# A change to a kernel

A Trainium2 kernel in raw Bass. Each change is traced through the code before it is run; then its result is given, and at the end why.

## The inputs

From the reference program:

~~~python
kernel_name = 'mk_adaln_d1_jaxref_r2_789f65'
~~~

The reference program's inputs, by name, type and shape:

~~~text
L0_attn_x: float32 [4, 2048, 512]
L0_attn_W_in: float32 [512, 1024]
L0_attn_conv_w: float32 [512, 1, 3]
L0_attn_W_B: float32 [512, 16]
L0_attn_W_C: float32 [512, 16]
L0_attn_W_delta: float32 [512, 512]
L0_attn_delta_base: float32 [512]
L0_attn_W_tau: float32 [512, 512]
L0_attn_A_log: float32 [512, 16]
L0_attn_W_out: float32 [512, 512]
L0_ffn_gate_W: float32 [512, 8]
L0_ffn_W1: float32 [8, 512, 256]
L0_ffn_b1: float32 [8, 256]
L0_ffn_W2: float32 [8, 256, 512]
L0_ffn_b2: float32 [8, 512]
L0_ffn_Ws1: float32 [512, 256]
L0_ffn_bs1: float32 [256]
L0_ffn_Ws2: float32 [256, 512]
L0_ffn_bs2: float32 [512]
L0_ffn_route_scale: float32 []
L0_c: float32 [4, 512]
L0_wmod: float32 [512, 3072]
~~~

## The kernel

This version passes the check below. Parts that the changes do not touch are left out, as marked.

~~~python
from contextlib import ExitStack
import numpy as np
import concourse.bass as bass
from concourse import mybir
ALU = mybir.AluOpType
ACT = mybir.ActivationFunctionType
F32 = mybir.dt.float32
BF16 = mybir.dt.bfloat16
AX_X = mybir.AxisListType.X
P = 128
BANK = 512
LN_EPS = 1e-5
DA_EPS = float(np.float32(1e-6))
DELTA_HI = 1e18
INV_GUARD = 1e-18
NO_SCORE = 3e38
Y_CAP = 1e9
def adaln_mamba_moe(nc, x, W_val, W_gate, taps, W_BC, W_deltaT, delta_base, W_tau, A_log, W_out, gate_W, W1, b1, W2, b2,
                    route_scale, cT, wmod, ident, onehot, out):
    NB, L, D = x.shape
    G = D // P
    N = A_log.shape[1]
    T = BANK
    TPB = T // P
    TB = 2 * T
    NQ = NB * L // T
    NK = NQ // 2
    NU = NK * G
    NC = NU * N
    QPB = L // T
    E = gate_W.shape[1]
    EX = E + 1
    HID = W1.shape[3]
    HT = HID // P
    MODS = wmod.shape[1] // D
    M_SA, M_CA, M_GA, M_SB, M_CB, M_GB = range(6)
    WIN = 2 * N
    BROW = 64
    AW = 3 * G
    AWB = 3
    HB = 6
    EXPERTS = (E,) + tuple(range(E))
    GROUPS = ((0, 1, 2), (3, 4, 5), (6, 7, 8))
    x_flat = x.rearrange("b l d -> (b l) d")
    out_flat = out.rearrange("b l d -> (b l) d")
    def dram(name, shape, dt=F32):
        return nc.dram_tensor(name, shape, dt).ap()
# ... lines 48 to 51 left out
    b2g_d = dram("b2_scaled", [NB, EX, D])
    c_d = dram("c_rows", [NK, N, TB])
    b_d = dram("b_parts", [NK, 3, N, TB], BF16)
    delta_d = dram("delta_rows", [NK, G, P, TB])
    u_d = dram("u_rows", [NK, G, P, TB])
    gate_d = dram("gate_rows", [NK, G, P, TB])
    gy_d = dram("gated_y", [NK, G, P, TB])
    h_d = dram("h_residual", [NQ, P, G, T])
    g_d = dram("expert_gates", [NQ, EX, T])
    with ExitStack() as ctx:
        ctx.enter_context(nc.allow_non_contiguous_dma(reason="tables and slices of blocks"))
        def sb(name, shape, dt=F32):
            return ctx.enter_context(nc.sbuf_tensor(name, shape, dt))
        def sem(name):
            return ctx.enter_context(nc.semaphore(name))
        def ge(eng, s, value):
            if value > 0:
                eng.wait_ge(s, value)
        ps = ctx.enter_context(nc.psum_tensor("ps", [P, 8, BANK], F32))
        JOB_BANK, JOB_BANKS, X_BANK = 0, 4, 4
# ... lines 72 to 76 left out
        inv_kappa = sb("inv_kappa", [P, N, G])
        coef = sb("coef", [P, N, G])
        delta_lo = sb("delta_lo", [P, G])
        tau_bias = sb("tau_bias", [P, G])
        consts = sb("consts", [P, 2])
        minus_one = sb("minus_one", [P, 1])
        modc = sb("modc", [P, MODS * G, NB])
        tapc = sb("tapc", [P, 3, G])
        vhalo = sb("vhalo", [P, G, 2 * NQ])
        b1_sb = sb("b1_sb", [P, EX * HT])
        b2g = sb("b2g", [EX, D])
        gw_sb = sb("gw_sb", [P, G, E])
        rs_sb = sb("rs_sb", [P, 1])
        wbc_sb = sb("wbc_sb", [P, G, 2 * N])
        dga = sb("dga", [P, G, P])
        delta = sb("delta", [P, 2, TB])
        nrd = sb("nrd", [P, 2, TB])
        us = sb("us", [P, 2, TB])
        gy = sb("gy", [P, TB])
        Cb = sb("Cb", [P, 2, TB])
        Brow = sb("Brow", [BROW + 3 * N, TB], BF16)
        inv = sb("inv", [P, 6, TB])
        th = sb("th", [P, 3, TB])
        abar = sb("abar", [P, 4, TB])
        hs = sb("hs", [P, 2, TB])
        ysum = sb("ysum", [P, TB])
        carry = sb("carry", [P, G, N])
        xa = sb("xa", [P, TPB, D])
        hT = sb("hT", [P, G * T])
        uu = sb("uu", [P, G, T])
        bc_sb = sb("bc_sb", [3 * N, 3 * T // 2])
        aw = sb("aw", [P, AWB, G * P])
        statsA = sb("statsA", [P, TPB, 6])
        momA = sb("momA", [P, TPB, 2])
        rstdA = sb("rstdA", [P, TPB, 2])
        x1 = sb("x1", [P, TPB, D])
        xn = sb("xn", [P, TPB, D])
        hf = sb("hf", [P, G, T])
        hid = sb("hid", [P, HB - 2, HT, T])
        w1r = sb("w1r", [P, 2, G, HID])
        w2r = sb("w2r", [P, 3, HT, D])
        gbc = sb("gbc", [P, 2, T])
        statsF = sb("statsF", [P, TPB, 6])
        momF = sb("momF", [P, TPB, 2])
        rstdF = sb("rstdF", [P, TPB, 2])
        sco = sb("sco", [P, TPB, E])
        best = sb("best", [P, TPB, E])
# ... lines 124 to 127 left out
        def flat(ap):
            return ap.rearrange("p a b -> p (a b)")
# ... lines 130 to 140 left out
        def hidden(p):
            i = p % HB
            return xn[:, 2 * (i - 3):2 * (i - 3) + 2, :] if i in (3, 4) else hid[:, i if i < 3 else 3]
        def col(b, m, g):
            return modc[:, m * G + g, b:b + 1]
        wmod_h = [inv[:].rearrange("p s t -> p (s t)")[:, 0:2 * G * D], abar[:].rearrange("p s t -> p (s t)"), hidf[:, 0:2 * G * D]]
        wdT = flat(x1[:]).rearrange("p (k n) -> p k n", k=G)
        wtau = flat(xn[:]).rearrange("p (k n) -> p k n", k=G)
        wdt = hf
        wval = flat(uu[:])
        halo = gy[:, 0:G * 2 * NQ].rearrange("p (g i) -> p g i", g=G)
        hx = hs[:, 0, 0:D]
        mrow = w2r[:].rearrange("p e h d -> p (e h) d")
        signs = w1r[:, 0].rearrange("p k h -> p (k h)").rearrange("p (m d) -> p m d", m=2)
# ... lines 155 to 161 left out
        NH = 2 * NQ
# ... lines 163 to 172 left out
        LOADS = 9
        with nc.Block() as block:
            @block.sync
            def _(sp):
# ... lines 177 to 197 left out
                sp.dma_start(gw_sb[:], gate_W.rearrange(kp, p=P)).then_inc(ld, 16)
                sp.dma_start(rs_sb[:], route_scale.partition_broadcast(P)).then_inc(ld, 16)
                sp.dma_start(wbc_sb[:], W_BC.rearrange(kp, p=P)).then_inc(ld, 16)
                sp.wait_ge(rows_v, 2)
# ... lines 202 to 208 left out
            def _(act):
                act.wait_ge(ld_c, 32)
                nc.scalar.activation(csilu, cs, ACT.Silu).then_inc(silu_done, 1)
                for g in range(G):
                    ins = nc.scalar.activation(absA[:, :, g], alog[:, g, :], ACT.Exp)
                ins.then_inc(a_done, 1)
                act.wait_ge(halo_c, 1)
                act.wait_ge(halo_v, 2)
                nc.scalar.activation(hspread[:, 0:1], hmom[:, 1:2], ACT.Sqrt, bias=consts[0:NH, 0:1]).then_inc(halo_sq, 1)
                act.wait_ge(wdt_mm, 1)
                for i in range(G):
                    nc.scalar.activation(wdt[:, i, :], ps[:, i, :], ACT.Identity).then_inc(wdt_ev, 1)
# ... lines 221 to 261 left out
            def _(dve):
                v = nc.vector
                count = [0]
                def done(ins):
                    count[0] += 1
                    ins.then_inc(setup_v, 1)
# ... lines 268 to 277 left out
                dve.wait_ge(mod_mm, 1)
                for m, add in enumerate((0.0, 1.0, 0.0, 0.0, 1.0, 0.0)):
                    done(v.tensor_scalar(mrow[0:NB, m, :], ps[0:NB, m, :], add, None, ALU.add))
                dve.wait_ge(setup_v, 6)
                for i, m in enumerate((M_GA, M_GB)):
# ... lines 283 to 285 left out
                for i in range(2):
                    done(v.tensor_scalar(signs[0:NB, i, :], signs[0:NB, i, :], -1.0, None, ALU.add))
                    done(v.tensor_scalar(mags[0:NB, i, :], mags[0:NB, i, :], 0.25, None, ALU.max))
                dve.wait_ge(setup_v, 14)
# ... lines 290 to 311 left out
                n = 4
                for step_, (m, op) in enumerate(((M_CA, ALU.mult), (M_SA, ALU.add))):
                    if step_:
                        dve.wait_ge(halo_v, n)
                    for g in range(G):
                        for side in range(2):
                            dst = halo[:, g, side * NQ:(side + 1) * NQ].rearrange("p (b r) -> p b r", r=QPB)
                            src = ps[:, 6, g * NH + side * NQ:g * NH + (side + 1) * NQ].rearrange("p (b r) -> p b r", r=QPB)
                            v.tensor_tensor(dst, dst if step_ else src,
                                            modc[:, m * G + g, :].unsqueeze(2).broadcast_to([P, NB, QPB]), op).then_inc(halo_v, 1)
                            n += 1
# ... lines 323 to 325 left out
                dve.wait_ge(base_mm, 1)
                done(v.tensor_copy(tau_bias[:], ps[:, 5, 0:G]))
                assert n + 1 == 5 + 4 * G
                dve.wait_ge(halo_val, 1)
                dve.wait_ge(ld, 16 * LOADS)
                for side in range(2):
                    done(v.tensor_tensor(vhalo[:, :, side * NQ:(side + 1) * NQ],
                                         ps[:, 6, 0:G * NH].rearrange("p (g i) -> p g i", g=G)[:, :, side * NQ:(side + 1) * NQ],
                                         tapc[:, 2 * side, :].unsqueeze(2).broadcast_to([P, G, NQ]), ALU.mult))
                dve.wait_ge(setup_v, count[0])
        u_ld = [sem("unit_loaded_0"), sem("unit_loaded_1")]
        C_ld = [sem("C_loaded_0"), sem("C_loaded_1")]
        B_ld = [sem("B_loaded_0"), sem("B_loaded_1")]
        nr_ln, nr_exp, nr_product, nr_minus, nrd_done = (
            sem("nrd_ln"), sem("nrd_exp"), sem("nrd_product"), sem("nrd_minus"), sem("nrd_done"))
        us_ld = [sem("u_loaded_0"), sem("u_loaded_1")]
        gate_ld, gy_st = sem("gate_loaded"), sem("gated_y_stored")
        sq_done, ln_done, inv_done, th_done, abar_done = (
            sem("square_done"), sem("ln_done"), sem("inverse_done"), sem("tanh_done"), sem("abar_done"))
        thinv_done, hC_done = sem("tanh_times_inverse_done"), sem("hC_done")
        B_ready, uB_done, p1_done, pw_done, bu_done, scan_done = (
            sem("B_ready"), sem("uB_done"), sem("abar_plus_1_done"), sem("weighted_done"), sem("bu_done"), sem("scan_done"))
        y_added, y_gated, carry_done = sem("y_added"), sem("y_gated"), sem("carry_done")
        ax_ld, a_stat, a_sqrt, a_rstd, a_xn = (
            sem("a_x_loaded"), sem("a_stats"), sem("a_sqrt"), sem("a_rstd"), sem("a_normalized"))
        tap_left, conv_done, b_split = sem("tap_left"), sem("conv_done"), sem("b_split")
        aw_ld = [sem(f"a_weight_{i}_loaded") for i in range(AWB)]
        mm_t, mm_gate, mm_val, mm_p, mm_bc = sem("mm_t"), sem("mm_gate"), sem("mm_val"), sem("mm_p"), sem("mm_bc")
        ev_t, ev_gate, ev_val, ev_p, ev_bc = sem("ev_t"), sem("ev_gate"), sem("ev_val"), sem("ev_p"), sem("ev_bc")
        silu_u, silu_g = sem("silu_u"), sem("silu_gate")
        a_abs, a_exp, a_relu, a_w, a_t, a_corr, a_ln, a_log1p, delta_done = (
            sem("a_abs"), sem("a_exp"), sem("a_relu"), sem("a_one_plus"), sem("a_rounded"), sem("a_correction"), sem("a_ln"), sem("a_log1p"),
            sem("delta_done"))
        st_gate, st_c, st_b, st_h, st_delta, st_u = (
            sem("gate_stored"), sem("c_stored"), sem("b_stored"), sem("h_stored"), sem("delta_stored"), sem("u_stored"))
        h_ld, gy_ld, wo_ld, b2_ld, g_st = (
            sem("h_loaded"), sem("gated_y_loaded"), sem("w_out_loaded"), sem("b2_loaded"), sem("gates_stored"))
        x1_ld, out_st = [sem(f"x1_tile_{i}_loaded") for i in range(TPB)], [sem(f"out_tile_{i}_stored") for i in range(TPB)]
        gb_ld = [sem("gate_rows_loaded_0"), sem("gate_rows_loaded_1")]
        w1_ld = [sem("w1_loaded_0"), sem("w1_loaded_1")]
        w2_ld = [sem(f"w2_loaded_{i}") for i in range(3)]
        mm_out, mm_t2, mm_log, mm_gT, mm_w1, mm_w2 = (
            sem("mm_out"), sem("mm_t2"), sem("mm_log"), sem("mm_gT"), sem("mm_w1"), sem("mm_w2"))
        ev_out, ev_t2, ev_log, ev_gT, ev_w1, ev_w2 = (
            sem("ev_out"), sem("ev_t2"), sem("ev_log"), sem("ev_gT"), sem("ev_w1"), sem("ev_w2"))
        f_dga, f_stat, f_sqrt, f_rstd, f_xn, f_top, f_gates, gelu_done, gated_hid = (
            sem("f_diagonal"), sem("f_stats"), sem("f_sqrt"), sem("f_rstd"), sem("f_normalized"), sem("f_top_steps"),
            sem("f_gates"), sem("gelu_done"), sem("gated_hidden"))
        NF = 6
        NS = len(stage)
        fold_ld, fold_st = [sem(f"fold_loaded_{i}") for i in range(NS)], [sem(f"fold_stored_{i}") for i in range(NS)]
        fold_rows, fold_done, fold_b2, fold_b2st = sem("fold_rows"), sem("fold_done"), sem("fold_b2"), sem("fold_b2_stored")
        def fold_src(i):
            b, j = divmod(i, NF)
            if j == 0:
                return W_out, woutg_d[b], G
            lo, hi = 2 * (j - 1), min(2 * j, EX)
            return (W2[lo:hi].rearrange("e p h d -> p e h d"), w2g_d[b, lo:hi].rearrange("e p h d -> p e h d"), HT * (hi - lo))
        def has(q):
            return 0 <= q < NQ
        def aw_consumed(i):
            q, j = divmod(i, AW)
            return (mm_val, mm_gate, mm_p)[j // G], G * q + j % G + 1
        def carries(c):
            u = unit(c)
            kept = L // TB - 1
            whole, part = divmod(u // G, L // TB)
            return whole * kept * G * N + part * G * N + c % (G * N) + 1
        def adds(c):
            return (N - 1) * (c // N) + c % N
        def unit(c):
            return c // N
        def hid_free(q, p):
            return 12 * q + (0, -4, 4)[p // 3]
        WINDOWS = range(-3, NQ + 3)
        def sync_slot(sp, H, r):
            c = WIN * H + r
            qa, qn, qf, qp, qx = H + 2, H + 3, H - 2, H - 3, H - 1
            def load_aw(q, j):
                if not has(q):
                    return
                i = AW * q + j
                if i >= AWB:
                    sm, value = aw_consumed(i - AWB)
                    sp.wait_ge(sm, value)
                if j < G:
                    src = W_val[:, j * D:(j + 1) * D]
                elif j < 2 * G:
                    src = W_gate[j - G]
                else:
                    src = wdt_d[j - 2 * G]
                sp.dma_start(aw[:, i % AWB, :], src).then_inc(aw_ld[i % AWB], 16)
            def load_w1(q, p):
                if not has(q):
                    return
                i = EX * q + p
                ge(sp, mm_w1, 2 * (i - 1))
                if p < 2:
                    sp.wait_ge(mm_out, TPB * (q + 1))
                sp.dma_start(w1r[:, i % 2], W1[EXPERTS[p]]).then_inc(w1_ld[i % 2], 16)
            def load_w2(q, grp):
                if not has(q):
                    return
                ge(sp, mm_w2, 12 * q + 4 * grp)
                for p in GROUPS[grp]:
                    sp.dma_start(w2r[:, p % 3], w2g_d[q // QPB, EXPERTS[p]]).then_inc(w2_ld[p % 3], 16)
            def load_gate_row(q, e):
                if not has(q):
                    return
                if e < 2:
                    sp.wait_ge(g_st, 16 * (q + 1))
                ge(sp, gated_hid, 8 * q + e - 1)
                sp.dma_start(gbc[:, e % 2, :], g_d[q, e, :].partition_broadcast(P)).then_inc(gb_ld[e % 2], 16)
            def store_half(dst, q, g0, g1, src):
                return sp.dma_start(dst[q // 2, g0:g1, :, (q % 2) * T:(q % 2 + 1) * T].rearrange("g p t -> p g t"), src)
            if 0 <= c + 1 < NC:
                k, n = (c + 1) // (G * N), (c + 1) % N
                ge(sp, hC_done, c)
                if (c + 1) % (G * N) == 0:
                    sp.wait_ge(st_c, 16 * (2 * k + 2))
                sp.dma_start(Cb[:, (c + 1) % 2, :], c_d[k, n, :].partition_broadcast(P)).then_inc(C_ld[(c + 1) % 2], 16)
            def load_unit(u):
                k, g = divmod(u, G)
                if g == 0:
                    sp.wait_ge(st_delta, 64 * k + 48)
                if g == 2:
                    sp.wait_ge(st_delta, 64 * (k + 1))
                ge(sp, abar_done, N * (u - 1))
                sp.dma_start(delta[:, u % 2, :], delta_d[k, g]).then_inc(u_ld[u % 2], 16)
            if r in (1, 17) and 0 <= c // N + 1 < NU and (c // N + 1) % G:
                load_unit(c // N + 1)
            if r == 18 and H % 2 and 0 <= (H + 1) // 2 < NK:
                load_unit(G * ((H + 1) // 2))
            if r in (8, 24) and 0 <= c // N + 1 < NU:
                u = c // N + 1
                if u % G == 0:
                    sp.wait_ge(st_u, 32 * (u // G + 1))
                ge(sp, uB_done, N * (u - 1))
                sp.dma_start(us[:, u % 2, :], u_d[u // G, u % G]).then_inc(us_ld[u % 2], 16)
            if r == 24 and H % 2 and 0 <= (H + 1) // 2 < NK:
                k = (H + 1) // 2
                sp.wait_ge(st_b, 16 * (2 * k + 2))
                ge(sp, B_ready, G * N * (k - 1))
                lo = BROW * (k % 2)
                sp.dma_start(Brow[lo:lo + 3 * N, :], b_d[k].rearrange("j n t -> (j n) t")).then_inc(B_ld[k % 2], 16)
            if r in (2, 18) and 0 <= c // N - 1 < NU:
                u = c // N - 1
                sp.wait_ge(y_gated, u + 1)
                sp.dma_start(gy_d[u // G, u % G], gy[:]).then_inc(gy_st, 16)
            if r in (10, 26) and 0 <= c // N < NU:
                u = c // N
                ge(sp, gy_st, 16 * u)
                if u + 1 < NU:
                    sp.wait_ge(nr_minus, u + 2)
                    sp.wait_ge(nrd_done, u + 2)
                if u % G == 0:
                    sp.wait_ge(st_gate, 16 * (2 * (u // G) + 2))
                sp.dma_start(gy[:], gate_d[u // G, u % G]).then_inc(gate_ld, 16)
            if r == 31:
                load_aw(qn, 3)
# ... lines 486 to 530 left out
            if r == 12:
                if has(qa):
                    sp.wait_ge(ev_bc, qa + 1)
                    sp.dma_start(c_d[qa // 2, :, half], bct[N:2 * N, :]).then_inc(st_c, 16)
            if r == 14 and has(qa):
                sp.wait_ge(b_split, 5 * (qa + 1))
# ... lines 537 to 553 left out
            if r == 23:
                load_w2(qf, 1)
            if r == 24:
                load_w1(qf, 8)
            if r == 28:
                if has(qx):
                    ge(sp, mm_w1, 2 * EX * qx)
                    if qx == 0:
                        for i in range(NS):
                            n_st = len(range(i, NF * NB, NS))
                            sp.wait_ge(fold_st[i], 16 * n_st)
                        sp.wait_ge(fold_b2st, 16 * NB)
                    sp.dma_start(wout, woutg_d[qx // QPB]).then_inc(wo_ld, 16)
                    sp.wait_ge(st_h, 16 * (qx + 1))
                    sp.dma_start(hf[:], h_d[qx]).then_inc(h_ld, 16)
            if r == 30:
                load_gate_row(qf, 7)
                load_w2(qf, 2)
            if r == 31:
                if has(qn):
                    sp.wait_ge(ev_t, G * (qn + 1))
                    sp.dma_start(h_d[qn], hTv).then_inc(st_h, 16)
            f = c + 8
            if 0 <= f < 2 * NF * NB + 4:
                if f % 2 == 0 and f // 2 < NF * NB:
                    i = f // 2
                    if i % NF == 0:
                        b = i // NF
                        ge(sp, fold_done, i)
                        ge(sp, fold_b2, b)
                        sp.dma_start(gbc[:, 0, :], rows_d[b, M_GA, :].partition_broadcast(P)).then_inc(fold_rows, 16)
                        sp.dma_start(gbc[:, 1, :], rows_d[b, M_GB, :].partition_broadcast(P)).then_inc(fold_rows, 16)
                    src, _, w = fold_src(i)
                    ge(sp, fold_st[i % NS], 16 * (i // NS))
                    dst = stage[i % NS][:, 0:w, :]
                    sp.dma_start(dst if i % NF == 0 else dst.rearrange("p (e h) d -> p e h d", h=HT), src).then_inc(fold_ld[i % NS], 16)
                i = (f - 3) // 2
                if f % 2 and 0 <= i < NF * NB:
                    _, dst, w = fold_src(i)
                    sp.wait_ge(fold_done, i + 1)
                    src = stage[i % NS][:, 0:w, :]
                    sp.dma_start(dst, src if i % NF == 0 else src.rearrange("p (e h) d -> p e h d", h=HT)).then_inc(fold_st[i % NS], 16)
                    if i % NF == NF - 1:
                        sp.wait_ge(fold_b2, i // NF + 1)
                        sp.dma_start(b2g_d[i // NF], fold_b2g).then_inc(fold_b2st, 16)
        def act_window(act, H, w):
            s = nc.scalar
            qa, qn, qf, qp = H + 2, H + 3, H - 2, H - 3
            c0 = WIN * H + 4 * w + 4
            states = [c for c in range(c0, c0 + 4) if 0 <= c < NC]
            def square(c):
                u = unit(c)
                if c % N == 0:
                    act.wait_ge(nrd_done, u + 1)
                ge(act, pw_done, c - 5)
                s.activation(inv[:, c % 6, :], nrd[:, u % 2, :], ACT.Square, bias=1.0,
                             scale=kappa[:, c % N, u % G:u % G + 1]).then_inc(sq_done, 1)
            def log(c):
                act.wait_ge(sq_done, c + 1)
                s.activation(inv[:, c % 6, :], inv[:, c % 6, :], ACT.Ln, bias=consts[:, 1:2]).then_inc(ln_done, 1)
            def exps(c):
                u = unit(c)
                act.wait_ge(ln_done, c + 1)
                s.activation(inv[:, c % 6, :], inv[:, c % 6, :], ACT.Exp, scale=-1.0).then_inc(inv_done, 1)
                ge(act, thinv_done, c - 2)
                s.activation(th[:, c % 3, :], delta[:, u % 2, :], ACT.Tanh,
                             scale=halfA[:, c % N, u % G:u % G + 1]).then_inc(th_done, 1)
                ge(act, scan_done, c - 3)
                s.activation(abar[:, c % 4, :], delta[:, u % 2, :], ACT.Exp,
                             scale=negA[:, c % N, u % G:u % G + 1]).then_inc(abar_done, 1)
            def take_t(q, gs):
                if has(q):
                    ge(act, st_delta, 32 * q)
                    for g in gs:
                        act.wait_ge(mm_t, G * q + g + 1)
                        s.activation(hTv[:, g, :], ps[:, bank_of["t", q, g], :], ACT.Identity,
                                     bias=col(q // QPB, M_SA, g), scale=col(q // QPB, M_CA, g)).then_inc(ev_t, 1)
            def take_gate(q, ms):
                if has(q):
                    for m in ms:
                        act.wait_ge(mm_gate, G * q + m + 1)
                        s.activation(xa[:, m, :], ps[:, bank_of["gate", q, m], :], ACT.Identity).then_inc(ev_gate, 1)
            def take_val(q, ms):
                if has(q):
                    ge(act, st_u, 16 * q)
                    ge(act, a_log1p, 2 * q)
                    for m in ms:
                        act.wait_ge(mm_val, G * q + m + 1)
                        o, middle = ps[:, bank_of["val", q, m], :], tapc[:, 1, m:m + 1]
                        s.activation(uu[:, m, 1:T - 1], o[:, 1:T - 1], ACT.Identity, scale=middle).then_inc(ev_val, 1)
                        s.activation(uu[:, m, 0:1], o[:, 0:1], ACT.Identity, scale=middle,
                                     bias=vhalo[:, m, q:q + 1]).then_inc(ev_val, 1)
                        s.activation(uu[:, m, T - 1:T], o[:, T - 1:T], ACT.Identity, scale=middle,
                                     bias=vhalo[:, m, NQ + q:NQ + q + 1]).then_inc(ev_val, 1)
            def silu_of_u(q):
                if has(q):
                    act.wait_ge(conv_done, G * (q + 1))
                    s.activation(uu[:], uu[:], ACT.Silu).then_inc(silu_u, 1)
            def silu_of_gate(q):
                if has(q):
                    act.wait_ge(ev_gate, G * (q + 1))
                    s.activation(xa[:], xa[:], ACT.Silu).then_inc(silu_g, 1)
            def take_p(q, gs):
                if has(q):
                    act.wait_ge(st_h, 16 * (q + 1))
                    for g in gs:
                        act.wait_ge(mm_p, G * q + g + 1)
                        s.activation(pre[:, g, :], ps[:, bank_of["p", q, g], :], ACT.Identity,
                                     bias=tau_bias[:, g:g + 1]).then_inc(ev_p, 1)
            def softplus_exp(q, gp):
                if has(q):
                    part = slice(2 * gp, 2 * gp + 2)
                    act.wait_ge(ev_p, G * q + 2 * gp + 2)
                    act.wait_ge(st_gate, 16 * (q + 1))
                    s.activation(lnw[:, part, :], pre[:, part, :], ACT.Abs).then_inc(a_abs, 1)
                    act.wait_ge(a_abs, 2 * q + gp + 1)
                    s.activation(lnw[:, part, :], lnw[:, part, :], ACT.Exp, scale=-1.0).then_inc(a_exp, 1)
                    s.activation(pre[:, part, :], pre[:, part, :], ACT.Relu).then_inc(a_relu, 1)
            def rounded(q, gp):
                if has(q):
                    part = slice(2 * gp, 2 * gp + 2)
                    act.wait_ge(a_exp, 2 * q + gp + 1)
                    act.wait_ge(st_u, 16 * (q + 1))
                    act.wait_ge(mm_bc, q + 1)
                    s.activation(tt1[:, part, :], lnw[:, part, :], ACT.Identity, bias=1.0).then_inc(a_w, 1)
                    act.wait_ge(a_w, 2 * q + gp + 1)
                    s.activation(tt1[:, part, :], tt1[:, part, :], ACT.Identity, bias=minus_one[:, 0:1]).then_inc(a_t, 1)
            def softplus_ln(q, gp):
                if has(q):
                    part = slice(2 * gp, 2 * gp + 2)
                    act.wait_ge(a_corr, 2 * q + gp + 1)
                    s.activation(lnw[:, part, :], lnw[:, part, :], ACT.Ln, bias=1.0).then_inc(a_ln, 1)
            def take_t2(q, gs):
                if has(q):
                    for g in gs:
                        act.wait_ge(mm_t2, G * q + g + 1)
                        s.activation(hf[:, g, :], ps[:, bank_of["t2", q, g], :], ACT.Identity,
                                     bias=col(q // QPB, M_SB, g), scale=col(q // QPB, M_CB, g)).then_inc(ev_t2, 1)
            def take_w1(q, e):
                if has(q):
                    ge(act, mm_w2, hid_free(q, e))
                    for h in range(HT):
                        act.wait_ge(mm_w1, HT * (EX * q + e) + h + 1)
                        s.activation(hidden(e)[:, h, :], ps[:, bank_of["w1", q, HT * e + h], :], ACT.Identity,
                                     bias=b1_sb[:, EXPERTS[e] * HT + h:EXPERTS[e] * HT + h + 1]).then_inc(ev_w1, 1)
            def gelu(q, grp):
                if has(q):
                    act.wait_ge(ev_w1, HT * (EX * q + GROUPS[grp][-1] + 1))
                    for e in GROUPS[grp]:
                        s.activation(hidden(e), hidden(e), ACT.Gelu).then_inc(gelu_done, 1)
            def inverse_delta(u, place):
                if 0 <= u < NU:
                    if place == "logs":
                        act.wait_ge(u_ld[u % 2], 16 * (u // 2 + 1))
                        ge(act, scan_done, N * (u - 1))
                        s.activation(nrd[:, u % 2, :], delta[:, u % 2, :], ACT.Ln, bias=delta_lo[:, u % G:u % G + 1]).then_inc(nr_ln, 1)
                    else:
                        act.wait_ge(nr_ln, u + 1)
                        s.activation(nrd[:, u % 2, :], nrd[:, u % 2, :], ACT.Exp, scale=-1.0).then_inc(nr_exp, 1)
# ... lines 713 to 830 left out
        def bank_held_to(j, at):
            kind, q, i = j
            start = {"t": WIN * (q - 3), "val": WIN * (q - 2), "gate": WIN * (q - 2), "p": WIN * (q - 2), "bc": WIN * (q - 2)}.get(
                kind, WIN * (q + 2))
            if kind in ("w2", "out"):
                return at + 1.95
            held = {"t": (29, 29, 30, 30), "val": (1.5, 2.5, 3.5, 3.9), "gate": (8.3, 8.4, 9.5, 9.6), "p": (10.9, 11, 11.4, 11.5),
                    "bc": (14,), "t2": (12, 12.1, 12.6, 12.7), "log": (14.95,), "gT": (15.9,),
                    "w1": (14.4, 14.5, 15.4, 15.5, 16.5, 16.6, 18, 18.1, 19.3, 19.4, 20.9, 21, 25.3, 25.4, 25.8, 25.9,
                           26.5, 26.6)}[kind]
            return start + held[i]
        bank_of, before, last, held = {}, {}, [None] * JOB_BANKS, [-1000 - i for i in range(JOB_BANKS)]
# ... lines 843 to 871 left out
        def pe_slot(pe, H, r):
            t = nc.tensor
            c = WIN * H + r
            def weights(i):
                pe.wait_ge(aw_ld[i % AWB], 16 * (i // AWB + 1))
                return aw[:, i % AWB, :].rearrange("p (k m) -> p k m", k=G)
            def job(j):
# ... lines 879 to 950 left out
                elif kind == "w2":
# ... lines 952 to 966 left out
                    mm.then_inc(mm_w2, 1)
            if 0 <= c + 1 < NC:
                k, n, u = (c + 1) // (G * N), (c + 1) % N, unit(c + 1)
                if (c + 1) % (G * N) == 0:
                    pe.wait_ge(B_ld[k % 2], 16 * (k // 2 + 1))
# ... lines 972 to 979 left out
        def dve_slot(dve, H, r):
# ... lines 981 to 983 left out
            def X(c):
                return flat(ps[:, X_BANK + 2 * (c % 2):X_BANK + 2 * (c % 2) + 2, :])
            def times_u(c):
                if 0 <= c < NC:
                    u = unit(c)
                    dve.wait_ge(B_ready, c + 1)
                    dve.wait_ge(us_ld[u % 2], 16 * (u // 2 + 1))
                    v.tensor_tensor(X(c), X(c), us[:, u % 2, :], ALU.mult).then_inc(uB_done, 1)
            def times_abar(c):
                if 0 <= c < NC:
                    dve.wait_ge(abar_done, c + 1)
                    dve.wait_ge(uB_done, c + 1)
                    v.scalar_tensor_tensor(X(c), abar[:, c % 4, :], 1.0, X(c), ALU.add, ALU.mult).then_inc(p1_done, 1)
            def times_weight(c):
                if 0 <= c < NC:
                    u = unit(c)
                    dve.wait_ge(thinv_done, c + 1)
                    dve.wait_ge(p1_done, c + 1)
                    v.scalar_tensor_tensor(X(c), X(c), coef[:, c % N, u % G:u % G + 1], inv[:, c % 6, :], ALU.mult,
                                           ALU.mult).then_inc(pw_done, 1)
            def times_ratio(c):
                if 0 <= c < NC:
                    u = unit(c)
                    dve.wait_ge(pw_done, c + 1)
                    v.scalar_tensor_tensor(X(c), nrd[:, u % 2, :], inv_kappa[:, c % N, u % G:u % G + 1], X(c), ALU.add,
                                           ALU.mult).then_inc(bu_done, 1)
            def scan(c):
                if 0 <= c < NC:
                    u = unit(c)
                    dve.wait_ge(bu_done, c + 1)
                    if c >= 2:
                        dve.wait_ge(y_added, adds(c - 1 if (c - 2) % N == 0 else c - 2))
                    first = (u // G) % (L // TB) == 0
                    v.tensor_tensor_scan(hs[:, c % 2, :], abar[:, c % 4, :], X(c),
                                         0.0 if first else carry[:, u % G, c % N:c % N + 1], ALU.mult, ALU.add).then_inc(scan_done, 1)
            def stats_of(src, st, mom, sm, base_):
                for tt in range(TPB):
                    v.bn_stats(st[:, tt, :], src[:, tt, :]).then_inc(sm, 1)
                dve.wait_ge(sm, base_ + TPB)
                for tt in range(TPB):
                    ins = v.bn_aggr(mom[:, tt, :], st[:, tt, :])
                ins.then_inc(sm, 1)
            def rstd_of(rstd, mom, sm, i):
                v.reciprocal(rstd[:, :, 0], rstd[:, :, 0]).then_inc(sm, 1)
                dve.wait_ge(sm, 2 * i + 1)
                v.scalar_tensor_tensor(rstd[:, :, 1], mom[:, :, 0], -1.0, rstd[:, :, 0], ALU.mult, ALU.mult).then_inc(sm, 1)
            def add_x1(kind, q, i, done, taken_):
                if has(q):
                    dve.wait_ge(done, i + 1)
                    j = i - (4 if kind == "out" else 12) * q
                    v.tensor_tensor(x1[:, j % TPB, :], ps[:, bank_of[kind, q, j], :], x1[:, j % TPB, :], ALU.add).then_inc(taken_, 1)
            def softplus(q, gp):
                if has(q):
                    part = slice(2 * gp, 2 * gp + 2)
                    dve.wait_ge(a_ln, 2 * q + gp + 1)
                    v.tensor_tensor(lnw[:, part, :], lnw[:, part, :], tt1[:, part, :], ALU.subtract).then_inc(a_log1p, 1)
                    dve.wait_ge(a_log1p, 2 * q + gp + 1)
                    dve.wait_ge(a_relu, 2 * q + gp + 1)
                    v.scalar_tensor_tensor(pre[:, part, :], pre[:, part, :], DELTA_HI, lnw[:, part, :], ALU.min, ALU.add).then_inc(delta_done, 1)
            def convolve(q, m):
                if has(q):
                    i = G * q + m + 1
                    o = ps[:, bank_of["val", q, m], :]
                    dve.wait_ge(ev_val, 3 * i)
                    v.scalar_tensor_tensor(uu[:, m, 1:T], o[:, 0:T - 1], tapc[:, 0, m:m + 1], uu[:, m, 1:T], ALU.mult,
                                           ALU.add).then_inc(tap_left, 1)
                    dve.wait_ge(tap_left, i)
                    v.scalar_tensor_tensor(uu[:, m, 0:T - 1], o[:, 1:T], tapc[:, 2, m:m + 1], uu[:, m, 0:T - 1], ALU.mult,
                                           ALU.add).then_inc(conv_done, 1)
            def split_b(q):
                if has(q):
                    o = ps[0:N, bank_of["bc", q, 0], :]
                    n = [5 * q]
                    def step(ins):
                        n[0] += 1
                        ins.then_inc(b_split, 1)
                        dve.wait_ge(b_split, n[0])
# ... lines 1061 to 1066 left out
            def top_two(q):
                n = [0]
                def step(ins, wait=True):
                    n[0] += 1
                    ins.then_inc(f_top, 1)
                    if wait:
                        dve.wait_ge(f_top, q * 13 + n[0])
# ... lines 1074 to 1077 left out
                for tt in range(TPB):
                    step(v.max(best[:, tt, :], sco[:, tt, :]), tt == TPB - 1)
                step(v.tensor_reduce(chosen[:, :, 0:2], best[:, :, 0:2].unsqueeze(3), AX_X, ALU.add))
                for tt in range(TPB):
                    step(v.match_replace(rest[:, tt, :], chosen[:, tt, :], sco[:, tt, :], 0.0), tt == TPB - 1)
                step(v.scalar_tensor_tensor(score, score, rs_sb[:, 0:1], rest[:], ALU.mult, ALU.subtract))
                step(v.tensor_reduce(gsum[:], score, AX_X, ALU.add))
                step(v.reciprocal(gsum[:], gsum[:]))
                assert n[0] == 13
                v.tensor_tensor(gates[:, :, 0:E], score, gsum[:].unsqueeze(2).broadcast_to([P, TPB, E]),
                                ALU.mult).then_inc(f_gates, 1)
            def early():
                if r == 4 and has(qf) and qf % QPB == 0:
                    ge(dve, mm_out, TPB * qf)
                    for g in range(G):
                        ins = v.tensor_scalar(dga[:, g, :], identity[:], col(qf // QPB, M_GA, g), None, ALU.mult)
                    ins.then_inc(f_dga, 1)
                if r == 10 and has(qf):
                    dve.wait_ge(f_sqrt, qf + 1)
                    rstd_of(rstdF, momF, f_rstd, qf)
                if r == 26 and has(qn):
                    dve.wait_ge(a_sqrt, qn + 1)
                    rstd_of(rstdA, momA, a_rstd, qn)
                if r in (1, 2, 3):
                    convolve(qa, r - 1)
            def late():
                if r in (2, 3, 4, 5):
                    add_x1("w2", qp, 12 * qp + 8 + r - 2, mm_w2, ev_w2)
                if r == 3:
                    convolve(qa, 3)
                for tt in {5: (0,), 6: (1,), 7: (2, 3)}.get(r, ()):
                    if has(qf):
                        dve.wait_ge(x1_ld[tt], 16 * (qf + 1))
                    add_x1("out", qf, 4 * qf + tt, mm_out, ev_out)
                if r == 8 and has(qf):
                    dve.wait_ge(ev_out, TPB * (qf + 1))
                    stats_of(x1, statsF, momF, f_stat, qf * (TPB + 1))
                if r == 12 and has(qa):
                    dve.wait_ge(mm_bc, qa + 1)
                    ge(dve, st_c, 16 * qa)
                    ge(dve, mm_w2, 12 * qf)
                    ge(dve, g_st, 16 * qf)
                    v.tensor_copy(bct, ps[0:2 * N, bank_of["bc", qa, 0], :]).then_inc(ev_bc, 1)
                if r == 13:
                    split_b(qa)
                if r == 14 and has(qf):
                    top_two(qf)
                if r == 15 and has(qf):
                    dve.wait_ge(mm_gT, qf + 1)
                    ge(dve, st_c, 16 * min(qa + 1, NQ))
                    v.tensor_copy(gT, ps[0:EX, bank_of["gT", qf, 0], :]).then_inc(ev_gT, 1)
                if r == 16:
                    softplus(qa, 0)
                if r == 19:
                    softplus(qa, 1)
                if r in (21, 22, 23, 24):
                    add_x1("w2", qf, 12 * qf + r - 21, mm_w2, ev_w2)
                if r == 22 and has(qn):
                    dve.wait_ge(ax_ld, 16 * (qn + 1))
                    stats_of(xa, statsA, momA, a_stat, qn * (TPB + 1))
                if r in (28, 29, 30, 31):
                    add_x1("w2", qf, 12 * qf + 4 + r - 28, mm_w2, ev_w2)
            times_weight(c)
            early()
            times_ratio(c)
            times_u(c + 1)
            scan(c)
            times_abar(c + 1)
            late()
        def pool_slot(pool, H, r):
            gp_ = nc.gpsimd
            c = WIN * H + r
            qa, qn, qf, qp = H + 2, H + 3, H - 2, H - 3
            def times_C(c):
                if 0 <= c < NC:
                    u = unit(c)
                    pool.wait_ge(scan_done, c + 1)
                    pool.wait_ge(C_ld[c % 2], 16 * (c // 2 + 1))
                    if (u // G) % (L // TB) + 1 < L // TB:
                        gp_.tensor_copy(carry[:, u % G, c % N:c % N + 1], hs[:, c % 2, TB - 1:TB]).then_inc(carry_done, 1)
                        pool.wait_ge(carry_done, carries(c))
                    gp_.tensor_tensor(hs[:, c % 2, :], hs[:, c % 2, :], Cb[:, c % 2, :], ALU.mult).then_inc(hC_done, 1)
                    if c % N:
                        pool.wait_ge(hC_done, c + 1)
                        if c % N == 1:
                            ge(pool, y_gated, u)
                        else:
                            pool.wait_ge(y_added, adds(c - 1))
                        gp_.tensor_tensor(ysum[:], hs[:, 1 - c % 2, :] if c % N == 1 else ysum[:], hs[:, c % 2, :],
                                          ALU.add).then_inc(y_added, 1)
                    if c % N == N - 1:
                        pool.wait_ge(gate_ld, 16 * (u + 1))
                        pool.wait_ge(y_added, adds(c))
                        gp_.tensor_tensor(gy[:], ysum[:], gy[:], ALU.mult).then_inc(y_gated, 1)
            def weight(c):
                if 0 <= c < NC:
                    u = unit(c)
                    pool.wait_ge(inv_done, c + 1)
                    pool.wait_ge(th_done, c + 1)
                    gp_.tensor_tensor(inv[:, c % 6, :], inv[:, c % 6, :], th[:, c % 3, :], ALU.mult).then_inc(thinv_done, 1)
            def normalize(dst, src, rstd, done):
                for tt in range(TPB):
                    ins = gp_.tensor_scalar(dst[:, tt, :], src[:, tt, :], rstd[:, tt, 0:1], rstd[:, tt, 1:2], ALU.mult, ALU.add)
                ins.then_inc(done, 1)
            def gating(q, p):
                if has(q):
                    e = EXPERTS[p]
                    pool.wait_ge(gelu_done, EX * q + p + 1)
                    pool.wait_ge(gb_ld[e % 2], 16 * (4 * q + e // 2 + 1))
                    gp_.tensor_tensor(hidden(p), hidden(p), gbc[:, e % 2, :].unsqueeze(1).broadcast_to([P, HT, T]),
                                      ALU.mult).then_inc(gated_hid, 1)
            def correction(q, gp):
                if has(q):
                    part = slice(2 * gp, 2 * gp + 2)
                    pool.wait_ge(a_t, 2 * q + gp + 1)
                    gp_.tensor_tensor(tt1[:, part, :], tt1[:, part, :], lnw[:, part, :], ALU.subtract).then_inc(a_corr, 1)
            def newton(u, place):
                if 0 <= u < NU:
                    if place == 0:
                        pool.wait_ge(nr_exp, u + 1)
                        ge(pool, gy_st, 16 * (u - 1))
                        gp_.tensor_tensor(gy[:], delta[:, u % 2, :], nrd[:, u % 2, :], ALU.mult).then_inc(nr_product, 1)
                    if place == 1:
                        pool.wait_ge(nr_product, u + 1)
                        gp_.tensor_scalar(gy[:], gy[:], 1.0, -2.0, ALU.mult, ALU.add).then_inc(nr_minus, 1)
                    if place == 2:
                        pool.wait_ge(nr_minus, u + 1)
                        gp_.tensor_tensor(nrd[:, u % 2, :], nrd[:, u % 2, :], gy[:], ALU.mult).then_inc(nrd_done, 1)
            times_C(c - 1)
            weight(c + 2)
            if r in (7, 8, 9):
                newton(c // N + 1, r - 7)
            if r in (25, 26, 27):
                newton(c // N + 1, r - 25)
            if r == 10 and has(qf):
                pool.wait_ge(f_rstd, 2 * qf + 2)
                normalize(xn, x1, rstdF, f_xn)
            if r in (13, 14):
                correction(qa, r - 13)
            if r in (18, 19):
                gating(qf, r - 17)
            if r in (22, 23, 24):
                gating(qf, r - 19)
            if r in (29, 30):
                gating(qf, r - 23)
            if r == 31:
                gating(qf, 8)
            f = c + 6
            if 0 <= f < 2 * NF * NB:
                i, part = divmod(f, 2)
                _, _, w = fold_src(i)
                lo, hi = 2 * part, min(2 * part + 2, w)
                if part == 0:
                    pool.wait_ge(fold_ld[i % NS], 16 * (i // NS + 1))
                    if i % NF == 0:
                        pool.wait_ge(fold_rows, 32 * (i // NF + 1))
                        ge(pool, fold_b2st, 16 * (i // NF))
                        gp_.tensor_tensor(fold_b2g, b2g[:], gbc[0:EX, 1, :], ALU.mult).then_inc(fold_b2, 1)
                if lo < hi:
                    row = gbc[:, 0 if i % NF == 0 else 1, :].unsqueeze(1).broadcast_to([P, hi - lo, T])
                    ins = gp_.tensor_tensor(stage[i % NS][:, lo:hi, :], stage[i % NS][:, lo:hi, :], row, ALU.mult)
                    if hi == w:
                        ins.then_inc(fold_done, 1)
        with nc.Block() as block:
            @block.sync
            def _(sp):
                for H in WINDOWS:
                    for r in range(WIN):
                        sync_slot(sp, H, r)
                for tt in range(TPB):
                    sp.wait_ge(out_st[tt], 16 * NQ)
            @block.scalar
            def _(act):
                for H in WINDOWS:
                    for w in range(WIN // 4):
                        act_window(act, H, w)
            @block.tensor
            def _(pe):
                for H in WINDOWS:
                    for r in range(WIN):
                        pe_slot(pe, H, r)
            @block.vector
            def _(dve):
                for H in WINDOWS:
                    for r in range(WIN):
                        dve_slot(dve, H, r)
            @block.gpsimd
            def _(pool):
                for H in WINDOWS:
                    for r in range(WIN):
                        pool_slot(pool, H, r)
def kernel(**inputs):
    import numpy as _np
# ... lines 1271 to 1274 left out
    NB, L, D = a["L0_attn_x"].shape
    E, _, H = a["L0_ffn_W1"].shape
    G = D // 128
# ... lines 1278 to 1283 left out
    laid = {
# ... lines 1285 to 1303 left out
        "onehot": _np.tile(_np.eye(a["L0_attn_A_log"].shape[1], dtype=_np.float32), (3, 1)).astype(
# ... lines 1305 to 1308 left out
    for name, arr in laid.items():
        arr = c(arr)
        arrays[f"in_{name}"] = arr
        args.append(nc.dram_tensor(f"in_{name}", arr.shape, _mybir.dt.from_np(arr.dtype), kind="ExternalInput").ap())
    args.append(nc.dram_tensor("out_0", a["L0_attn_x"].shape, _mybir.dt.float32, kind="ExternalOutput").ap())
# ... lines 1314 to 1317 left out
~~~

## The check

Each version is built for the chip and then run in the instruction-level simulator with its race detector on. The run must end, and the outputs must be finite and agree with the reference within bounds. A version can fail by a data race, a semaphore race, a deadlock, NaN or inf, wrong values, a read of memory that it has not written, or a refusal by the build. The simulator fills memory that was never written with NaN and refuses most reads of bytes that still belong to an earlier tile.

## Change 1, to the kernel above

~~~diff
--- before.py
+++ after.py
@@ -438,12 +438,6 @@
                 sp.dma_start(gbc[:, e % 2, :], g_d[q, e, :].partition_broadcast(P)).then_inc(gb_ld[e % 2], 16)
             def store_half(dst, q, g0, g1, src):
                 return sp.dma_start(dst[q // 2, g0:g1, :, (q % 2) * T:(q % 2 + 1) * T].rearrange("g p t -> p g t"), src)
-            if 0 <= c + 1 < NC:
-                k, n = (c + 1) // (G * N), (c + 1) % N
-                ge(sp, hC_done, c)
-                if (c + 1) % (G * N) == 0:
-                    sp.wait_ge(st_c, 16 * (2 * k + 2))
-                sp.dma_start(Cb[:, (c + 1) % 2, :], c_d[k, n, :].partition_broadcast(P)).then_inc(C_ld[(c + 1) % 2], 16)
             def load_unit(u):
                 k, g = divmod(u, G)
                 if g == 0:
@@ -573,6 +567,12 @@
                 if has(qn):
                     sp.wait_ge(ev_t, G * (qn + 1))
                     sp.dma_start(h_d[qn], hTv).then_inc(st_h, 16)
+            if 0 <= c < NC:
+                k, n = c // (G * N), c % N
+                ge(sp, hC_done, c - 1)
+                if c % (G * N) == 0:
+                    sp.wait_ge(st_c, 16 * (2 * k + 2))
+                sp.dma_start(Cb[:, c % 2, :], c_d[k, n, :].partition_broadcast(P)).then_inc(C_ld[c % 2], 16)
             f = c + 8
             if 0 <= f < 2 * NF * NB + 4:
                 if f % 2 == 0 and f // 2 < NF * NB:
~~~

### Trace

1. The diff has two hunks.
 - Hunk 1 removes, at the head of `sync_slot`, the load of `Cb[:, (c + 1) % 2, :]` with its waits `hC_done >= c` and, at a chunk start, `st_c`.
 - Hunk 2 adds, after the `r == 31` block and before the fold block, the load of `Cb[:, c % 2, :]` with waits `hC_done >= c - 1` and `st_c`, incrementing `C_ld[c % 2]` by 16.
 State c's load moves from the head of slot c-1 to near the end of slot c.

2. Contents and counts. Before, slot -1 loaded state 0 and slot NC-2 loaded state NC-1. Now slot 0 loads state 0 and slot NC-1 loads state NC-1. `0 <= c < NC` gives exactly NC loads. State 0 goes to half 0 and needs `C_ld[0] >= 16`; state 1 to half 1, 16; state 17 to half 1, `16 * (17 // 2 + 1)` = 144, its ninth load. The source `c_d[k, n, :]` uses the same k and n per state.

3. Is Cb overwritten too early? State c reuses the half of c-2. `hC_done >= c-1` means states 0 to c-2 have multiplied. For c=2 the wait is 1, so state 0 is read; for c=17 it is 16, so state 15 is read. That is the old threshold with the index shifted. It also orders the same-parity increment after Pool's previous `C_ld` wait, so two loads in flight never share a semaphore. This matters because the Trainium skill's DMA page says partial completions of two such DMAs can fill one count.

4. Is `c_d` complete? State 0 has k=0 and waits `st_c >= 32`: the stores of q=0 and q=1, issued at r=12 of H=-2 and H=-1. The wait at k=1 is 64, covering q=2 and q=3, issued at H=0 and 1, before slot 64 when WIN is 32. All precede the load on this queue.

5. Removed ordering: the middle of slot c formerly followed `hC_done >= c`; now only `hC_done >= c-2` from the previous slot. Did another transfer lean on this?
 - `delta` waits `abar_done >= N*(u-1)`, which covers the unit two back.
 - `us` waits `uB_done` likewise; `Brow` waits `B_ready`.
 - The `gy` store waits `y_gated >= u+1`; the `gy` load waits `gy_st`, `nr_minus` and `nrd_done`.
 - `gbc` waits `gated_hid`, `g_st` or `fold_done`.
 Each printed transfer names its own reader.

6. Could the later issue close a cycle? In slot s, before the new line, loads through s-1 are issued. Pool runs `times_C(c - 1)` first in slot c, so Pool slot s needs only load s-1. A wait in sync slot s for Pool slot s or earlier can be met.
 - r=2: `y_gated` for the previous unit comes from Pool slot r=0 and needs load r=-1.
 - r=10: `nrd_done >= u+2` comes from Pool slot r=9 and needs load 8; 9 is issued.
 - r=30: `gated_hid >= 8q+6` comes from Pool slot 29 and needs load 28.
 - Fold at c=1: i=3, part 1 runs in Pool slot 1 and needs load 0. The new block also stands before the fold wait, so load 1 is out too.

7. Vector: `scan(c)` waits for state c-2's add, or c-1's when c % 16 is 2. DVE slot 12 needs state 10 and slot 13 needs state 11, against loads 11 and 13 issued before the r=12 and r=14 waits. DVE slot 2 needs state 1, issued at sync slot 1; no printed wait in sync slot 1 needs it.

8. Scalar runs ahead: window w handles states 4w+4 to 4w+7. `exps(4w+7)` needs `scan_done >= 4w+4`, whose last scan needs state 4w+1's add. Only sync slots 4w and 4w+1 could hang by waiting for the end of window w.
 - r=1, 17: `abar_done` stops at the previous unit's last state, made two windows earlier.
 - r=8: `uB_done` is equally old.
 - r=24: `load_w1(qf, 8)` waits for matmuls of p<=6, while the bank table has Scalar emptying p=6 near 25.3, after them.
 - r=28: `mm_w1` needs banks emptied in window 6, needing at most load 25.
 - r=31: `ev_t` needs at most load 29; 30 is issued.
 The bodies of `job` and `pe_slot` are partly left out, as are the sync lines for other r; nothing is assumed about them.

9. Last trip: slot NC-1 loads NC-1, Pool slot NC consumes it, and WINDOWS extends beyond. Units 0 and NU-1 gain no extra wait.

10. The riskiest access is the late `Cb` write; `ge(sp, hC_done, c - 1)` closes reuse, and `times_C(c - 1)` running one Pool slot later closes liveness. The lost prefetch costs time only, on the printed lines. The remaining doubt is an unseen sync wait at the head of a Scalar window. A pass is forecast.

Verdict before the run: it passes the check (chance of passing: 80 in 100).

### Result

The version deadlocked.

~~~text
DeadlockException: Deadlock detected!
simulate(): machine quiescent with 12 timeline(s) still parked — deadlock:
  Core 0: PL waits for SP, SP waits for PL.
  Core 0: PL is stuck at I-29329 (TensorCopy, kernel.py:1157): C_loaded_0 (Sem125) is 208 and must be >= 224. SP I-580 (DMACopy, kernel.py:575) would add 16, but comes 1 instruction after I-578, where SP is stuck; 242 more instructions would add to it.
  Core 0: SP is stuck at I-578 (DMACopy, kernel.py:477): nrd_done (Sem133) is 2 and must be >= 3. PL I-29339 (TensorTensor, kernel.py:1205) would add 1, but comes 6 instructions after I-29329, where PL is stuck; 29 more instructions would add to it.
  Core 0: ACT is stuck at I-4245 (EventSemaphore, just before kernel.py:609): nrd_done (Sem133) is 2 and must be >= 3. PL I-29339 (TensorTensor, kernel.py:1205) would add 1, but comes 6 instructions after I-29329, where PL is stuck; 29 more instructions would add to it.
  Core 0: PE is stuck at I-11909 (Matmult, kernel.py:975): scan_done (Sem150) is 28 and must be >= 29. DVE I-202
~~~

## Trying a fix

Pool's carry copy needs `C_loaded_0 >= 224`. By `16 * (c // 2 + 1)` that is state 26, in slot 27. SP stands in slot 26 at the `gy` load, where u is 1, waiting for `nrd_done >= 3`. `newton(2, 2)` supplies it, but in Pool slot 27, after `times_C(26)`. Hunk 2 put load 26 behind this wait, closing the cycle. Step 6 checked r=10, whose product is in slot 9, but not r=26. Scalar waits on the same `nrd_done`; the message is cut in PE's line. Load 26 must precede the wait. Moving the block just before the `gy` load keeps state c in slot c, mends every H, and puts the load ahead of later sync waits too; shifting only r=26 would not.

~~~diff
--- before.py
+++ after.py
@@ -467,4 +467,10 @@
                 sp.wait_ge(y_gated, u + 1)
                 sp.dma_start(gy_d[u // G, u % G], gy[:]).then_inc(gy_st, 16)
+            if 0 <= c < NC:
+                k, n = c // (G * N), c % N
+                ge(sp, hC_done, c - 1)
+                if c % (G * N) == 0:
+                    sp.wait_ge(st_c, 16 * (2 * k + 2))
+                sp.dma_start(Cb[:, c % 2, :], c_d[k, n, :].partition_broadcast(P)).then_inc(C_ld[c % 2], 16)
             if r in (10, 26) and 0 <= c // N < NU:
                 u = c // N
@@ -568,10 +574,4 @@
                     sp.wait_ge(ev_t, G * (qn + 1))
                     sp.dma_start(h_d[qn], hTv).then_inc(st_h, 16)
-            if 0 <= c < NC:
-                k, n = c // (G * N), c % N
-                ge(sp, hC_done, c - 1)
-                if c % (G * N) == 0:
-                    sp.wait_ge(st_c, 16 * (2 * k + 2))
-                sp.dma_start(Cb[:, c % 2, :], c_d[k, n, :].partition_broadcast(P)).then_inc(C_ld[c % 2], 16)
             f = c + 8
             if 0 <= f < 2 * NF * NB + 4:
~~~

Load 26 now leaves before SP waits, so `times_C(26)` and then `newton(2, 2)` can run. The `hC_done >= c - 1` reuse guard, the counts and the `st_c` thresholds are unchanged. Two doubts remain: a left-out sync wait in a slot 4w might need the end of Scalar window w, hence load 4w+1, and a left-out transfer might have leaned on the older `hC_done >= c`. The printed waits show neither, so a pass is likely. Chance of passing: 85 in 100.

The patched version passed the check.

The pass confirms that the cycle is gone and that the race detector accepts the new order; the patched version was not run on a chip. The patch cures the fault and adds no wait. State c's load stays in slot c, but its place near the end of the slot is given up. The patch forecast's doubts about left-out waits in slots 4w and left-out transfers were guesses; nothing failed there in this run. Moving the load for r = 26 alone was not run; it too would remove the reported cycle at every H.

## Why change 1 failed

The deciding rule is program order on two in-order streams: a wait can be met only if neither its producer nor anything ahead of that producer needs an instruction behind the wait. It comes from the code's order and the message. The Trainium skill's DMA page adds that semaphore waits happen on the issuing sequencer before dispatch.

Before the change, slot 25 issued load 26 at its head. The same cycle would hang a chip (not run).

The trace in hindsight. Step 6 went wrong. Its rule was right: a wait in sync slot s can be met if it needs Pool slot s or earlier. But it tested the block `if r in (10, 26)` at its first value alone.

The printed calls differ. `if r in (7, 8, 9)` ends one slot before r = 10, while `if r in (25, 26, 27)` ends one slot after r = 26, which the step's own rule does not admit.

Step 5 named this wait but judged only memory reuse. Step 10's claim that `times_C(c - 1)` one slot later "closes liveness" is therefore false. So is its claim that the lost prefetch "costs time only, on the printed lines", because the lines that close the cycle are all printed. Its remaining doubt pointed at Scalar windows instead of Pool. Steps 3 and 4 hold on recount.

To carry over. When a load moves later on an in-order queue, test every wait that it now stands behind, for each r that the guard admits. For each one, find the producer's slot and ask whether the producer or an instruction ahead of it needs the moved load, directly or through a wait on another engine.
